# Routing list build: lots unrolled over a three-deep ring, with one-hot lane work shared by Pool, ACT and DVE and the token number folded into the lane factor

A Trainium2 kernel in raw Bass, reviewed for correctness before it was run.

## The reference

~~~python
import numpy as np
import jax
import jax.numpy as jnp
def _softmax(x, axis=-1):
    return jax.nn.softmax(x, axis=axis)
def _gelu(x):
    return jax.nn.gelu(x, approximate=True)
def _silu(x):
    return jax.nn.silu(x)
def _sigmoid(x):
    return jax.nn.sigmoid(x)
def _layernorm(x, axis=-1, eps=1e-05):
    m = jnp.mean(x, axis=axis, keepdims=True)
    v = jnp.var(x, axis=axis, keepdims=True)
    return (x - m) / jnp.sqrt(v + eps)
def _scatter_add(tgt, idx, src, axis=0):
    return tgt.at[idx].add(src)
def _segment_sum(src, seg, n):
    return jax.ops.segment_sum(src, seg, n)
kernel_name = 'mk_seq_postln_d1_jaxref_r4_27f0d5'
def setup_inputs(seed: int=0):
    np.random.seed(seed)
    _w = jnp.asarray
    def _L0_attn_setup():
        import jax, jax.numpy as jnp
        import numpy as np
        HEAD_DIM = 64
        ROPE_BASE = 10000.0
        def _rope(y):
            B, H, T, hd = y.shape
            theta = jnp.exp(jnp.log(ROPE_BASE) * jnp.arange(hd // 2, dtype=jnp.float32) / hd)
            args = jnp.arange(T, dtype=jnp.float32)[:, None] * theta
            c, s = (jnp.cos(args), jnp.sin(args))
            y2 = y.reshape(B, H, T, hd // 2, 2)
            x0, x1 = (y2[..., 0], y2[..., 1])
            return jnp.stack([x0 * c - x1 * s, x0 * s + x1 * c], axis=-1).reshape(B, H, T, hd)
        key = jax.random.key(seed)
        ks = jax.random.split(key, 5)
        B, T, D = (2, 512, 256)
        scale = 1.0 / np.sqrt(D)
        return {'x': jax.random.normal(ks[0], (B, T, D), dtype=jnp.float32), 'wq': jax.random.normal(ks[1], (D, D), dtype=jnp.float32) * scale, 'wk': jax.random.normal(ks[2], (D, D), dtype=jnp.float32) * scale, 'wv': jax.random.normal(ks[3], (D, D), dtype=jnp.float32) * scale, 'wo': jax.random.normal(ks[4], (D, D), dtype=jnp.float32) * scale}
    _L0_attn_in = _L0_attn_setup()
    def _L0_ffn_setup():
        import jax, jax.numpy as jnp
        import numpy as np
        E, G, TOPK = (32, 16, 2)
        HID, INTER, A_INTER = (256, 512, 128)
        CAP_FACTOR = 1.25
        SCALE = 0.05
        def _stats(x):
            mean = x.mean(-1, keepdims=True)
            std = jnp.std(x, axis=-1, keepdims=True, ddof=1)
            mn = x.min(-1, keepdims=True)
            mx = x.max(-1, keepdims=True)
            l2 = jnp.linalg.norm(x, axis=-1, keepdims=True)
            sp = (jnp.abs(x) < 1e-06).astype(x.dtype).mean(-1, keepdims=True)
            return jnp.concatenate([mean, std, mn, mx, l2, sp], -1)
        key = jax.random.key(seed)
        ks = jax.random.split(key, 8)
        B, N = (4, 256)
        s = lambda k, shape, sc: jax.random.normal(k, shape, jnp.float32) * sc
        return {'x': jax.random.normal(ks[0], (B, N, HID), jnp.float32), 'r1_w': s(ks[1], (HID // 2, HID + 6), 0.02), 'r1_b': jnp.zeros((HID // 2,), jnp.float32), 'r2_w': s(ks[2], (E, HID // 2), 0.02), 'w_up': s(ks[3], (E, 2 * INTER, HID), 0.02), 'w_down': s(ks[4], (E, HID, INTER), 0.02), 'a_up': s(ks[5], (G, 2 * A_INTER, HID), 0.02), 'a_down': s(ks[6], (G, HID, A_INTER), 0.02)}
    _L0_ffn_in = _L0_ffn_setup()
    _d = {'L0_attn_x': _L0_attn_in['x'], 'L0_attn_wq': _L0_attn_in['wq'], 'L0_attn_wk': _L0_attn_in['wk'], 'L0_attn_wv': _L0_attn_in['wv'], 'L0_attn_wo': _L0_attn_in['wo'], 'L0_ffn_r1_w': _L0_ffn_in['r1_w'], 'L0_ffn_r1_b': _L0_ffn_in['r1_b'], 'L0_ffn_r2_w': _L0_ffn_in['r2_w'], 'L0_ffn_w_up': _L0_ffn_in['w_up'], 'L0_ffn_w_down': _L0_ffn_in['w_down'], 'L0_ffn_a_up': _L0_ffn_in['a_up'], 'L0_ffn_a_down': _L0_ffn_in['a_down']}
    _x0 = _d['L0_attn_x']
    _d['L0_attn_x'] = jax.random.normal(jax.random.fold_in(jax.random.key(seed), 1), (4, 2048, 256), dtype=_x0.dtype)
    del _x0
    return _d
def reference(L0_attn_x, L0_attn_wq, L0_attn_wk, L0_attn_wv, L0_attn_wo, L0_ffn_r1_w, L0_ffn_r1_b, L0_ffn_r2_w, L0_ffn_w_up, L0_ffn_w_down, L0_ffn_a_up, L0_ffn_a_down):
    def _L0_attn_ref(x, wq, wk, wv, wo):
        import jax, jax.numpy as jnp
        import numpy as np
        HEAD_DIM = 64
        ROPE_BASE = 10000.0
        def _rope(y):
            B, H, T, hd = y.shape
            theta = jnp.exp(jnp.log(ROPE_BASE) * jnp.arange(hd // 2, dtype=jnp.float32) / hd)
            args = jnp.arange(T, dtype=jnp.float32)[:, None] * theta
            c, s = (jnp.cos(args), jnp.sin(args))
            y2 = y.reshape(B, H, T, hd // 2, 2)
            x0, x1 = (y2[..., 0], y2[..., 1])
            return jnp.stack([x0 * c - x1 * s, x0 * s + x1 * c], axis=-1).reshape(B, H, T, hd)
        B, T, D = x.shape
        hd = HEAD_DIM
        H = D // hd
        qk_scale = hd ** (-0.25)
        def split_heads(y):
            return y.reshape(B, T, H, hd).transpose(0, 2, 1, 3)
        q = split_heads(x @ wq.T) * qk_scale
        k = split_heads(x @ wk.T) * qk_scale
        v = split_heads(x @ wv.T)
        q, k = (_rope(q), _rope(k))
        mask = jnp.where(jnp.tril(jnp.ones((T, T), dtype=bool)), 0.0, -jnp.inf).astype(x.dtype)
        energy = jnp.einsum('bhtd,bhld->bhtl', q, k) + mask
        attn = jax.nn.softmax(energy, axis=-1)
        out = jnp.einsum('bhtl,bhld->bhtd', attn, v)
        out = out.transpose(0, 2, 1, 3).reshape(B, T, D)
        return out @ wo.T
    def _L0_ffn_ref(x, r1_w, r1_b, r2_w, w_up, w_down, a_up, a_down):
        import jax, jax.numpy as jnp
        import numpy as np
        E, G, TOPK = (32, 16, 2)
        HID, INTER, A_INTER = (256, 512, 128)
        CAP_FACTOR = 1.25
        SCALE = 0.05
        def _stats(x):
            mean = x.mean(-1, keepdims=True)
            std = jnp.std(x, axis=-1, keepdims=True, ddof=1)
            mn = x.min(-1, keepdims=True)
            mx = x.max(-1, keepdims=True)
            l2 = jnp.linalg.norm(x, axis=-1, keepdims=True)
            sp = (jnp.abs(x) < 1e-06).astype(x.dtype).mean(-1, keepdims=True)
            return jnp.concatenate([mean, std, mn, mx, l2, sp], -1)
        B, N, C = x.shape
        xf = x.reshape(-1, C)
        T = xf.shape[0]
        cap = int(CAP_FACTOR * T / E)
        ri = jnp.concatenate([xf, _stats(xf)], -1)
        h = jax.nn.gelu(ri @ r1_w.T + r1_b, approximate=False)
        probs = jax.nn.softmax(h @ r2_w.T, -1)
        topp, topi = jax.lax.top_k(probs, TOPK)
        wnorm = topp / topp.sum(-1, keepdims=True)
        eids = jnp.arange(E)
        hit = topi[..., None] == eids
        routed = hit.any(1)
        Wc = jnp.where(hit, wnorm[..., None], 0.0).sum(1)
        score = jnp.where(routed, probs, -jnp.inf)
        idx = jnp.argsort(-score, axis=0)[:cap].T
        valid = jnp.take_along_axis(routed.T, idx, 1)
        w = jnp.take_along_axis(Wc.T, idx, 1) * valid
        xe = xf[idx]
        up = jnp.einsum('eci,eji->ecj', xe, w_up)
        gate, upv = jnp.split(up, 2, axis=-1)
        hact = jax.nn.silu(gate) * upv
        ye = jnp.einsum('ecj,eoj->eco', hact, w_down)
        out = jnp.zeros((T, C), xf.dtype).at[idx.reshape(-1)].add((w[..., None] * ye).reshape(-1, C))
        Wmask = jnp.zeros((T, E), xf.dtype).at[idx, eids[:, None]].add(w)
        gw = SCALE * Wmask.reshape(T, G, E // G).sum(-1)
        aup = jnp.einsum('tc,gjc->tgj', xf, a_up)
        ag, av = jnp.split(aup, 2, axis=-1)
        ah = jax.nn.silu(ag) * av
        ay = jnp.einsum('tgj,goj->tgo', ah, a_down)
        out = out + jnp.einsum('tg,tgo->to', gw, ay)
        return out.reshape(B, N, C)
    x = L0_attn_x
    x = _layernorm(x + _L0_attn_ref(x, L0_attn_wq, L0_attn_wk, L0_attn_wv, L0_attn_wo), axis=-1)
    x = _layernorm(x + _L0_ffn_ref(x, L0_ffn_r1_w, L0_ffn_r1_b, L0_ffn_r2_w, L0_ffn_w_up, L0_ffn_w_down, L0_ffn_a_up, L0_ffn_a_down), axis=-1)
    return x
_drawn_inputs = setup_inputs
def setup_inputs(seed=0):
    import zlib
    import numpy as np
    out = dict(_drawn_inputs(seed))
    spreads = {'L0_ffn_r1_b': (0.0, 0.8)}
    factors = {'L0_ffn_r1_w': 5.906,
     'L0_ffn_r2_w': 5.839,
     'L0_ffn_w_up': 5.828,
     'L0_ffn_w_down': 5.841,
     'L0_ffn_a_up': 8.0,
     'L0_ffn_a_down': 8.0}
    for name, (base, spread) in spreads.items():
        noise = np.random.default_rng([zlib.crc32(name.encode()), seed]).standard_normal(out[name].shape)
        drawn = base * np.exp(spread * noise) if base else spread * noise
        out[name] = jnp.asarray(drawn.astype(out[name].dtype))
    for name, factor in factors.items():
        out[name] = (out[name] * factor).astype(out[name].dtype)
    return out
~~~

## The kernel before

This version passed the check below.

Parts that the change does not touch are left out, as marked.

~~~python
from contextlib import ExitStack
import numpy as np
import concourse.bass as bass
from concourse import mybir
P = 128
HEADS = 4
HD = 64
D = 256
HID = 128
NSTAT = 6
E = 32
TOPK = 2
GROUPS = 16
INTER = 512
A_INTER = 128
ADAPT_SCALE = 0.05
LN_EPS = 1e-5
SPARSE_EPS = 1e-6
MASKED = -1e30
DROPPED = float(1 << 20)
THETA = (
    0x3F800000, 0x3F93CFE5, 0x3FAAB0D4, 0x3FC51C50, 0x3FE39EA9, 0x40036CF5, 0x4017C496, 0x402F4244,
# ... lines 23 to 26 left out
ALU = mybir.AluOpType
ACT = mybir.ActivationFunctionType
AX = mybir.AxisListType
# ... lines 30 to 37 left out
ONE = 1
AHEAD = 4
PROBS_RING = 8
PT_RING = 4
CH = 512
def raw(ap):
    return ap.bitcast(F32)
ROUNDS = (
# ... lines 46 to 55 left out
PROJECTION = ("qt", "kt", "proj", "v", "rope", "xt", "dup")
# ... lines 57 to 120 left out
def attention(nc, dram, NB, NT):
    order, units, chunks, banks, products_at, early, late = attention_slots(NB, NT)
    CHUNKS = len(chunks)
    first_chunk = np.concatenate([[0], np.cumsum(banks)]).tolist()
    COUNT = NB * NT
    FIRST = NT + 4
# ... lines 127 to 158 left out
    with ExitStack() as ctx:
        def sb(name, shape, dt=F32):
            return ctx.enter_context(nc.sbuf_tensor(name, shape, dt))
        def sem(name):
            return ctx.enter_context(nc.semaphore(name))
        s_ps = ctx.enter_context(nc.psum_tensor("scores_ps", [P, AHEAD, CH], F32))
        t_ps = ctx.enter_context(nc.psum_tensor("probs_t_ps", [P, 2, CH], F32))
        o_ps = ctx.enter_context(nc.psum_tensor("out_ps", [P, HEADS, HD], F32))
        m_ps = ctx.enter_context(nc.psum_tensor("misc_ps", [P, CH], F32))
# ... lines 168 to 289 left out
        def _(pe):
            for semaphore in (values_done, scores_ready, probs_turned, attn_turned, x1_turned, kt_turned):
                pe.sem_inc(semaphore, ONE)
            def three(out, parts_l, parts_r, start=True, stop=True):
                for n, (a, b) in enumerate(((0, 0), (0, 1), (1, 0))):
                    mm = pe.matmul(out, parts_l(a), parts_r(b), start=start and n == 0, stop=stop and n == 2)
                return mm
            def project(out, ring, cols):
                for c in range(2):
                    mm = three(out, lambda a: x_t_parts[:, ring, a, c, :], lambda b: w_qkv[:, b, c, cols],
                               start=c == 0, stop=c == 1)
                return mm
            def turn_heads(out, first):
                for h in range(HEADS):
                    mm = pe.transpose(out[:, h * P:(h + 1) * P],
# ... lines 305 to 307 left out
            pe.wait_ge(masks_set, 3)
            def first_project(n, r, start=False):
                pe.wait_ge(xt_split, n + 1)
                if not start:
# ... lines 312 to 328 left out
            reads, user = [], [None]
            def claim(who, semaphore, value, beside=None):
                if user[0] != beside or beside is None:
                    while reads:
# ... lines 333 to 336 left out
            def scores(g):
# ... lines 338 to 345 left out
                out = s_ps[:, g % AHEAD, 0:hi - lo]
                pe.wait_ge(exp_done, ONE + max(g - AHEAD + 1, 0))
                diagonal = c == banks[u] - 1
                for part_ in range(2):
# ... lines 350 to 389 left out
            def step(kind, k):
# ... lines 391 to 422 left out
                elif kind == "hidden" and k % 2:
# ... lines 424 to 428 left out
                    three(out, lambda a: w_r1s[:, a, :], lambda b: x1_ts[:, b].rearrange("p a b -> p (a b)"),
                          start=False).then_inc(hid_done, 1)
            for g in range(AHEAD):
                scores(g)
# ... lines 433 to 436 left out
        def _(act):
            for semaphore in (exp_done, hid_copied, qk_copied, v_copied, q_copied, probs_copied[1]):
                act.sem_inc(semaphore, ONE)
            def upper_xt(n, r, loaded, start=False):
                act.wait_ge(xt_loaded[r], loaded)
                if not start:
# ... lines 443 to 451 left out
            def copy_roped(n):
                act.wait_ge(roped_ready, n + 1)
                act.copy(roped[:, :, 1], roped[:, :, 0]).then_inc(roped_twice, 1)
            def copy_qt(out_ps, n, cols):
                act.wait_ge(qt_turned, n + 1)
                act.copy(q_t[:, :, cols], out_ps.rearrange("p (h d) -> p h d", h=HEADS)).then_inc(q_copied, 1)
            def copy_kt(out_ps, n, cols):
                act.wait_ge(kt_turned, ONE + n + 1)
                act.copy(k_st[:, :, cols], out_ps.rearrange("p (h d) -> p h d", h=HEADS)).then_inc(k_upper, 1)
            def first_project(n, r, t, start=False):
                if start:
                    act.wait_ge(qk_proj, 1)
# ... lines 464 to 466 left out
                copy_v(s_ps[:, 2 + r, 0:D], n, t)
            def first_turned(n, cols):
                copy_qt(t_ps[:, 0, :], n, cols)
                copy_kt(t_ps[:, 1, :], n, cols)
# ... lines 471 to 485 left out
            def exp(g):
# ... lines 487 to 489 left out
                if c == 0:
                    act.wait_ge(max_ready, u + 1)
                    if h == 0 and m >= 2:
                        act.wait_ge(sums_read, ONE + m - 1)
                act.wait_ge(probs_turned, ONE + max(g - PROBS_RING + 1, 0))
                act.activation(probs[:, g % PROBS_RING, 0:hi - lo], s_ps[:, g % AHEAD, 0:hi - lo], ACT.Exp,
                               bias=neg_max[:, u % 8:u % 8 + 1], accum_out=sums[:, m % 2, h, c:c + 1])\
                   .then_inc(exp_done, 1)
            def copy(g):
                lo, hi = keys(g)
                act.wait_ge(probs_turned, ONE + g + 1)
                act.wait_ge(values_done, ONE + max(g - PT_RING + 1, 0))
                act.copy(probs_t[:, g % PT_RING, 0:hi - lo], t_ps[:, g % 2, 0:hi - lo]).then_inc(probs_copied[1], 1)
            unit_end = [g - c + banks[u] for g, (u, c) in enumerate(chunks)]
# ... lines 504 to 512 left out
            def split_q(m):
                act.wait_ge(scores_ready, ONE + first_chunk[HEADS * max(m - 1, 0)])
                act.wait_ge(q_copied, ONE + nth_projected[order[m]] + 1)
                act.copy(q_parts[:, m % 2, 0], q_t[:, :, cols(*order[m])]).then_inc(q_upper, 1)
            def step(kind, k):
                if kind == "q_split":
# ... lines 519 to 536 left out
                elif kind == "stats":
# ... lines 538 to 540 left out
                    act.activation(squares[:], row, ACT.Square, accum_out=powers_of[:, 1:2])
                    act.activation(absolute[:], row, ACT.Abs).then_inc(abs_ready, 1)
                elif kind == "x1t_read":
                    act.wait_ge(x1_turned, ONE + k + 1)
# ... lines 545 to 559 left out
        def _(dve):
            for semaphore in (attn_ready, resid_done, k_lower, probs_copied[0], sums_read, rope_mul):
                dve.sem_inc(semaphore, ONE)
            dve.memset(power[:, 0:1], -0.5).then_inc(consts_set, 1)
            dve.memset(power[:, 1:3], 0.5).then_inc(consts_set, 1)
# ... lines 565 to 574 left out
            dve.tensor_tensor(w_r1s[:, 1, :], src, raw(w_r1s[:, 0, :]), ALU.subtract).then_inc(weights_split, 1)
            def lower_k(out_ps, n, cols):
                dve.wait_ge(k_upper, n + 1)
                low = k_st[HD:P, :, cols]
# ... lines 579 to 607 left out
            def copy(g):
                lo, hi = keys(g)
                dve.wait_ge(probs_turned, ONE + g + 1)
                dve.wait_ge(values_done, ONE + max(g - PT_RING + 1, 0))
                dve.tensor_copy(probs_t[:, g % PT_RING, 0:hi - lo], t_ps[:, g % 2, 0:hi - lo])\
                   .then_inc(probs_copied[0], 1)
# ... lines 614 to 618 left out
            def step(kind, k):
# ... lines 620 to 627 left out
                elif kind == "norm":
# ... lines 629 to 631 left out
                    dve.tensor_tensor(attn[:, r].rearrange("p (h d) -> p h d", h=HEADS), o_ps[:],
                                      norm_by[:, r].to_broadcast([P, HEADS, HD]), ALU.mult).then_inc(attn_ready, 1)
                elif kind == "ot_read":
                    dve.wait_ge(attn_upper, k + 1)
# ... lines 636 to 645 left out
                elif kind == "ln":
# ... lines 647 to 649 left out
                    dve.drain()
                    dve.tensor_scalar(mean_var[:, 2:3], mean_var[:, 1:2], LN_EPS, None, ALU.add).then_inc(var_ready, 1)
                elif kind == "x1":
                    dve.wait_ge(rstd_ready, k + 1)
# ... lines 654 to 685 left out
        def _(pool):
            pool.sem_inc(stats_ready, ONE)
            for m in (ident, ident_b, causal):
                pool.memset(m[:], 0.0).then_inc(consts_set, 1)
            wait(pool, consts_set, 6, pool_passed)
            for m in (ident, ident_b):
                pool.affine_select(out=m[:], in_=m[:], compare_op=ALU.not_equal, fill=1.0, base=0,
# ... lines 693 to 695 left out
            def lower_xt(n, r):
                wait(pool, xt_upper, n + 1, pool_passed)
                pool.tensor_tensor(x_t_parts[:, r, 1], x_t[:, r], raw(x_t_parts[:, r, 0]), ALU.subtract)\
                    .then_inc(xt_split, 1)
# ... lines 700 to 741 left out
def chunk_owner(banks, c, u):
    if banks == 1:
        return u % 2
    return 0 if c == 0 else 1
def route(nc, dram, NTT, cap, slot_token, slot_weight, w_raw, w_loaded):
    G = P // E
    TG = NTT // G
    N = TG * P
    SL = slot_token.shape[2]
    COLS = E * SL
    BITS = 30
    LOT = 8
    LOTS = NTT * TOPK // LOT
    assert TG % 4 == 0 and NTT % 16 == 0 and N <= 4096
    with ExitStack() as ctx:
        def sb(name, shape, dt=F32):
            return ctx.enter_context(nc.sbuf_tensor(name, shape, dt))
        def sem(name):
            return ctx.enter_context(nc.semaphore(name))
        ps = [ctx.enter_context(nc.psum_tensor(f"route_ps{b}", [P, 512], F32)) for b in range(8)]
        full = [P, TG, G, E]
        prob, work, hit1, hit2, routed = (sb(n, full) for n in ("prob", "work", "hit1", "hit2", "routed"))
        key_t, above, equal, count = (sb(n, [P, N]) for n in ("key_t", "above", "equal", "count"))
        one = [P, TG, G]
        best1, best2, best_w, total = (sb(n, one) for n in ("best1", "best2", "best_w", "total"))
        gate = sb("gate", [P, TG, G, TOPK])
        dest, dest_hi, dest_lo = (sb(n, [P, TG, G, TOPK]) for n in ("dest", "dest_hi", "dest_lo"))
        dest_i, hi_i, lo_i = (sb(n, [P, TG, G, TOPK], I32) for n in ("dest_i", "hi_i", "lo_i"))
        token1 = sb("token1", one)
        rank_e = sb("rank_e", [P, E])
        w_r2 = sb("w_r2", [P, E])
        b_r1 = sb("b_r1", [P, 1])
        ident = sb("ident2", [P, P])
        same_e = sb("same_e", [P, P])
        before_g = sb("before_g", [P, P])
        lane_hot = sb("lane_hot", [P, 2, LOT, P])
        lane_off = sb("lane_off", [P, 2, P])
        lane_at = sb("lane_at", [P, 2, LOT])
        col_eq = sb("col_eq", [P, 2, LOT, COLS])
        col_hot = sb("col_hot", [P, 2, LOT, 2, COLS])
        unit = sb("unit", [P, 1])
        hpre = sb("hpre", [P, NTT * P])
        key_b = sb("key_b", [P, N], BF16)
        passed_b = sb("passed_b", [P, N], BF16)
        iota_p = sb("iota_p", [P, P])
        iota_c = sb("iota_c", [P, COLS])
        thr = sb("thr", [P, 1])
        cand = sb("cand", [P, 1])
        dropped = sb("dropped", [P, 1], I32)
        cnt = sb("cnt", [P, 4])
        cnt_r = sb("cnt_r", [P, 2], F32R)
        same_r = sb("same_r", [P, P], F32R)
        need = sb("need", [P, 1])
        offset = sb("offset", [P, 1])
        base_e = sb("base_e", [P, 1])
        base_i = sb("base_i", [P, 1], I32)
        empty = sb("empty", [P, COLS])
        tok_f = sb("tok_f", [P, COLS])
        loaded, consts, cleared = sem("route_loaded"), sem("route_consts"), sem("route_cleared")
        gelu_done, logits_done, shifted, exped = sem("gelu_done"), sem("logits_done"), sem("shifted"), sem("exped")
        hid_loaded = [sem(f"hid_loaded{b}") for b in range(NTT // 16)]
        key_ready, key_turned, key_copied = sem("key_ready"), sem("key_turned"), sem("key_copied")
        counted, summed = sem("counted"), sem("summed")
        slots_ready, slots_turned = sem("slots_ready"), sem("slots_turned")
        dest_ready, lane_copied, lane_even, lane_odd = sem("dest_ready"), sem("lane_copied"), sem("lane_even"), sem("lane_odd")
        col_ready, listed = sem("col_ready"), sem("listed")
        LISTED, ODD = 2, LOT // 2 + 1
        def at(tensor, n, width=1):
            return tensor[:].rearrange("p a b c -> p (a b c)")[:, bass.ds(n, width)]
        pool_passed, sp_passed = sem("pool_passed_b"), sem("sp_passed_b")
        block = ctx.enter_context(nc.Block())
        @block.sync
        def _(sp):
            sp.dma_start(w_r2[:], dram["w_r2"]).then_inc(loaded, 16)
            sp.dma_start(b_r1[:], dram["b_r1"]).then_inc(loaded, 16)
            for b in range(NTT // 16):
                for g in range(G):
                    part = slice((g * TG + 4 * b) * P, (g * TG + 4 * b + 4) * P)
                    sp.dma_start(hpre[:, part], dram["hidden"][:, part]).then_inc(hid_loaded[b], 16)
            for e in range(2):
                load_weights(sp, dram, w_raw, w_loaded, e, 0, e)
        @block.gpsimd
        def _(pool):
            pool.memset(ident[:], 0.0).then_inc(cleared, 1)
            pool.memset(same_e[:], 0.0).then_inc(cleared, 1)
            pool.memset(before_g[:], 0.0).then_inc(cleared, 1)
            wait(pool, cleared, 3, pool_passed)
            pool.affine_select(out=ident[:], in_=ident[:], compare_op=ALU.not_equal, fill=1.0, base=0,
                               pattern=[[-1, P]], channel_multiplier=1).then_inc(consts, 1)
            pool.iota(iota_p[:], [[1, P]], base=0, channel_multiplier=0,
                      allow_small_or_imprecise_dtypes=True).then_inc(consts, 1)
            pool.iota(iota_c[:], [[1, COLS]], base=0, channel_multiplier=0,
                      allow_small_or_imprecise_dtypes=True).then_inc(consts, 1)
            pool.iota(rank_e[:], [[-1, E]], base=E, channel_multiplier=0,
                      allow_small_or_imprecise_dtypes=True).then_inc(consts, 1)
            pool.iota(token1[:], [[P, TG], [N, G]], base=1, channel_multiplier=1,
                      allow_small_or_imprecise_dtypes=True).then_inc(consts, 1)
            pool.iota(base_i[:], [[0, 1]], base=0, channel_multiplier=1).then_inc(consts, 1)
            n = 3
            for m, ds_ in ((same_e, range(1 - G, G)), (before_g, range(1, G))):
                for d in ds_:
                    wait(pool, cleared, n, pool_passed)
                    pool.affine_select(out=m[:], in_=m[:], compare_op=ALU.not_equal, fill=1.0, base=-d * E,
                                       pattern=[[1, P]], channel_multiplier=-1).then_inc(cleared, 1)
                    n += 1
            pool.sem_inc(lane_copied, ONE)
            wait(pool, dest_ready, 1, pool_passed)
            def lanes(b, r):
                wait(pool, listed, LISTED + b - 1, pool_passed)
                wait(pool, lane_odd, ODD + (LOT // 2) * (b - 1), pool_passed)
                pool.tensor_copy(lane_at[:, r], at(dest_lo, LOT * b, LOT)).then_inc(lane_copied, 1)
                wait(pool, lane_copied, ONE + b + 1, pool_passed)
                for n in range(0, LOT, 2):
                    pool.tensor_scalar(lane_hot[:, r, n, :], iota_p[:], lane_at[:, r, n:n + 1], None, ALU.is_equal)\
                        .then_inc(lane_even, 1)
            with pool.Fori(0, LOTS // 2) as j:
                for r in range(2):
                    lanes(2 * j + r, r)
        CLEARED = 3 + (2 * G - 1) + (G - 1)
        @block.scalar
        def _(act):
            act.wait_ge(loaded, 32)
            for b in range(NTT // 16):
                act.wait_ge(hid_loaded[b], 16 * G)
                for g in range(G):
                    part = hpre[:, (g * TG + 4 * b) * P:(g * TG + 4 * b + 4) * P]
                    act.activation(part, part, ACT.Gelu, bias=b_r1[:]).then_inc(gelu_done, 1)
            act.sem_inc(lane_odd, ODD)
            act.wait_ge(shifted, NTT // 16)
            flat = prob[:].rearrange("p a b c -> p (a b c)")
            act.activation(flat, flat, ACT.Exp).then_inc(exped, 1)
            def lanes(b, r):
                act.wait_ge(lane_copied, ONE + b + 1)
                act.wait_ge(listed, LISTED + b - 1)
                for n in range(1, LOT, 2):
                    h = n // 2 % 2
                    act.activation(lane_off[:, h], iota_p[:], ACT.Abs, scale=-1.0, bias=lane_at[:, r, n:n + 1])
                    act.drain()
                    act.activation(lane_hot[:, r, n, :], lane_off[:, h], ACT.Relu, scale=-1.0, bias=unit[:])\
                       .then_inc(lane_odd, 1)
            with act.Fori(0, LOTS // 2) as j:
                for r in range(2):
                    lanes(2 * j + r, r)
        @block.tensor
        def _(pe):
            pe.wait_ge(loaded, 32)
            for b in range(NTT // 16):
                pe.wait_ge(gelu_done, G * (b + 1))
                for a in range(16):
                    q = 16 * b + a
                    tile = (q % G) * TG + q // G
                    mm = pe.matmul(ps[b][:, a * E:(a + 1) * E], hpre[:, tile * P:(tile + 1) * P], w_r2[:],
                                   start=True, stop=True)
                mm.then_inc(logits_done, 1)
            pe.wait_ge(consts, 1)
# ... lines 897 to 901 left out
                    mm.then_inc(key_turned, 1)
            pe.wait_ge(cleared, CLEARED)
            with pe.Fori(0, BITS) as i:
                pe.wait_ge(counted, i + 1)
                pe.matmul(ps[0][:, 0:2], same_r[:], cnt_r[:], start=True, stop=True).then_inc(summed, 1)
            for n, (m, c) in enumerate(((same_e, 1), (before_g, 2), (before_g, 3))):
                pe.wait_ge(counted, BITS + 1 + n)
                pe.matmul(ps[1 + n][:, 0:1], m[:], cnt[:, c:c + 1], start=True, stop=True).then_inc(summed, 1)
            pe.wait_ge(slots_ready, 1)
            for j in range(TG):
                mm = pe.transpose(ps[4 + j // 4][:, (j % 4) * P:(j % 4 + 1) * P], count[:, j * P:(j + 1) * P], ident[:])
            mm.then_inc(slots_turned, 1)
            def lists(b, r, first=False, last=False):
                pe.wait_ge(col_ready, b + 1)
                for n in range(LOT):
                    if n % 2:
                        pe.wait_ge(lane_odd, ODD + LOT // 2 * b + n // 2 + 1)
                    else:
                        pe.wait_ge(lane_even, LOT // 2 * b + n // 2 + 1)
                    mm = pe.matmul(ps[0][:, 0:2 * COLS], lane_hot[:, r, n, :], col_hot[:, r, n].rearrange("p a b -> p (a b)"),
                                   start=first and n == 0, stop=last and n == LOT - 1, skip_group_check=True)
                mm.then_inc(listed, 1)
            pe.sem_inc(listed, LISTED)
            lists(0, 0, first=True)
            lists(1, 1)
            with pe.Fori(1, LOTS // 2 - 1) as j:
                for r in range(2):
                    lists(2 * j + r, r)
            lists(LOTS - 2, 0)
            lists(LOTS - 1, 1, last=True)
        @block.vector
        def _(dve):
            def bc(x):
                return x[:].rearrange("p a b -> p (a b)").unsqueeze(2).to_broadcast([P, NTT, E])
            def rows(x):
                return x[:].rearrange("p a b c -> p (a b) c")
            m1 = best1[:].rearrange("p a b -> p (a b)")
            for b in range(NTT // 16):
                dve.wait_ge(logits_done, b + 1)
                logits = ps[b][:].rearrange("p (a e) -> p a e", e=E)
                dve.tensor_reduce(m1[:, 16 * b:16 * (b + 1)], logits, AX.X, ALU.max)
                dve.drain()
# ... lines 944 to 978 left out
            dve.drain()
            dve.reciprocal(total[:], total[:])
            dve.drain()
            dve.tensor_tensor(gate[:, :, :, 0], best1[:], total[:], ALU.mult)
            dve.tensor_tensor(gate[:, :, :, 1], best2[:], total[:], ALU.mult)
            dve.tensor_copy(base_e[:], base_i[:])
            dve.memset(thr[:], 0.0)
            for c in range(TG // 4):
                dve.wait_ge(key_turned, c + 1)
                dve.tensor_copy(key_t[:, c * 512:(c + 1) * 512], ps[4 + c][:])
            dve.drain()
            dve.tensor_copy(key_b[:], key_t[:].bitcast(BF16).rearrange("p (n a) -> p n a", a=2)[:, :, 1])
            dve.memset(unit[:], 1.0)
            dve.memset(raw(cnt_r[:, 1:2]), 0.0)
            dve.wait_ge(cleared, CLEARED)
            dve.drain()
            dve.tensor_copy(same_r[:], same_e[:])
            dve.tensor_scalar(cand[:].bitcast(I32), thr[:].bitcast(I32), 1 << (BITS - 1), None, ALU.bitwise_or)
            dve.drain()
            for i in range(BITS):
                bit = BITS - 1 - i
                keys_, passed = (key_b, passed_b[:]) if bit >= 16 else \
                    (key_t, work[:].rearrange("p a b c -> p (a b c)")[:, 0:N])
                dve.tensor_scalar(passed, keys_[:], cand[:], None, ALU.is_ge, ALU.add,
                                  accum_out=cnt_r[:, 0:1]).then_inc(counted, 1)
# ... lines 1004 to 1036 left out
            dve.drain()
            dve.scalar_tensor_tensor(count[:], count[:], offset[:], above[:], ALU.add, ALU.mult).then_inc(slots_ready, 1)
            dve.wait_ge(slots_turned, 1)
            for c in range(TG // 4):
# ... lines 1041 to 1043 left out
                dve.tensor_tensor(rows(work), rows(hit), rows(prob), ALU.mult)
                dve.drain()
                dve.tensor_reduce(dest[:, :, :, k], work[:], AX.X, ALU.add)
                dve.drain()
            dve.tensor_scalar(dest_i[:], dest[:], -1.0, None, ALU.add)
            dve.drain()
            dve.tensor_scalar(hi_i[:], dest_i[:], 7, None, ALU.arith_shift_right)
            dve.tensor_scalar(lo_i[:], dest_i[:], P - 1, None, ALU.bitwise_and)
            dve.drain()
            dve.tensor_copy(dest_hi[:], hi_i[:])
            dve.tensor_copy(dest_lo[:], lo_i[:]).then_inc(dest_ready, 1)
            dve.drain()
            def columns(b, r):
                full_lot = [P, LOT // TOPK, TOPK, COLS]
                eq = col_eq[:, r].rearrange("p (q k) c -> p q k c", k=TOPK)
                cols = iota_c[:].unsqueeze(1).to_broadcast([P, LOT, COLS])
                dve.tensor_tensor(col_eq[:, r], cols, at(dest_hi, LOT * b, LOT).unsqueeze(2).to_broadcast([P, LOT, COLS]),
                                  ALU.is_equal)
                dve.drain()
                dve.wait_ge(listed, LISTED + b - 1)
                q = LOT // TOPK
                tok = token1[:].rearrange("p a b -> p (a b)")[:, bass.ds(q * b, q)]
                dve.tensor_tensor(col_hot[:, r, :, 0, :].rearrange("p (q k) c -> p q k c", k=TOPK), eq,
                                  tok.unsqueeze(2).unsqueeze(3).to_broadcast(full_lot), ALU.mult)
                dve.tensor_tensor(col_hot[:, r, :, 1, :], col_eq[:, r],
                                  at(gate, LOT * b, LOT).unsqueeze(2).to_broadcast([P, LOT, COLS]), ALU.mult)\
                   .then_inc(col_ready, 1)
            with dve.Fori(0, LOTS // 2) as j:
                for r in range(2):
                    columns(2 * j + r, r)
            dve.wait_ge(listed, LISTED + LOTS)
            dve.tensor_scalar(empty[:], ps[0][:, 0:COLS], 0.0, DROPPED, ALU.is_equal, ALU.mult)
            dve.tensor_copy(slot_weight[:].rearrange("p a b -> p (a b)"), ps[0][:, COLS:2 * COLS])
            dve.drain()
            dve.scalar_tensor_tensor(tok_f[:], ps[0][:, 0:COLS], -1.0, empty[:], ALU.add, ALU.add)
            dve.drain()
            dve.tensor_copy(slot_token[:].rearrange("p a b -> p (a b)"), tok_f[:])
UP = 2 * 2 * INTER
DOWN = INTER // P * D
AUP = 2 * 2 * A_INTER
ADOWN = D
W = UP + DOWN + AUP + ADOWN
def load_weights(sp, dram, w_raw, w_loaded, e, group, r):
    sp.dma_start(w_raw[:, r, 0:UP + DOWN], dram["w_expert"][e]).then_inc(w_loaded[r], 16)
    sp.dma_start(w_raw[:, r, UP + DOWN:], dram["w_adapter"][group]).then_inc(w_loaded[r], 16)
def experts(nc, dram, T, cap, slot_token, slot_weight, w_raw, w_loaded):
    SL = slot_token.shape[2]
    slots = [min(P, cap - t * P) for t in range(SL)]
    PAIRS = INTER // P + 1
    PART = W // PAIRS
    assert W % PAIRS == 0 and SL >= 2
    with ExitStack() as ctx:
        def sb(name, shape, dt=F32):
            return ctx.enter_context(nc.sbuf_tensor(name, shape, dt))
        def sem(name):
            return ctx.enter_context(nc.semaphore(name))
        up_ps = ctx.enter_context(nc.psum_tensor("up_ps", [P, 2, 2, 512], F32))
        y_ps = ctx.enter_context(nc.psum_tensor("y_ps", [P, 2, 512], F32))
        x_ps = ctx.enter_context(nc.psum_tensor("x_ps", [P, 2, 512], F32))
# ... lines 1103 to 1132 left out
        def ring(e, r):
            return (e - r) // 2
        def lists(tensor, e):
            return tensor[:, bass.ds(e, 1), :].rearrange("p a b -> p (a b)")
        @block.sync
        def _(sp):
            with sp.Fori(1, E // 2) as i:
                for r in range(2):
                    wait(sp, w_split, PAIRS * (2 * i + r - 1), sp_passed)
                    load_weights(sp, dram, w_raw, w_loaded, 2 * i + r, i, r)
        @block.gpsimd
        def _(pool):
            pool.memset(ident[:], 0.0).then_inc(cleared, 1)
            pool.memset(rows[:], 0.0).then_inc(cleared, 1)
            wait(pool, cleared, 2, pool_passed)
            pool.affine_select(out=ident[:], in_=ident[:], compare_op=ALU.not_equal, fill=1.0, base=0,
                               pattern=[[-1, P]], channel_multiplier=1).then_inc(ident_set, 1)
            def gather(e, r, free):
                if free:
                    wait(pool, xe_turned, e - 1, pool_passed)
                    wait(pool, gathered[r], 16 * SL * ring(e, r), pool_passed)
                pool.tensor_copy(token_in[:, r, :], lists(slot_token, e)).then_inc(listed_in, 1)
                wait(pool, listed_in, e + 1, pool_passed)
                for t, n in enumerate(slots):
                    pool.indirect_dma_start(
                        out=rows[0:n, r, t, :], out_offset=None, in_=dram["x1"],
                        in_offset=bass.IndirectOffsetOnAxis(ap=token_in[0:n, r, t:t + 1], axis=0),
                        bounds_check=T - 1, oob_is_err=False).then_inc(gathered[r], 16)
            def stage(e, r, free):
                if free:
                    wait(pool, scattered, 16 * SL * (e - 1), pool_passed)
                    wait(pool, out_ready, SL * (e - 1), pool_passed)
                pool.tensor_copy(token[:, r, :], lists(slot_token, e)).then_inc(staged, 1)
                pool.tensor_copy(weight[:, r, :], lists(slot_weight, e)).then_inc(staged, 1)
            def scatter(e, r):
                wait(pool, staged, 2 * e + 2, pool_passed)
                wait(pool, scattered, 16 * SL * e, pool_passed)
                for t, n in enumerate(slots):
                    wait(pool, out_ready, SL * e + t + 1, pool_passed)
                    pool.indirect_dma_start(
                        out=dram["acc"], out_offset=bass.IndirectOffsetOnAxis(ap=token[0:n, r, t:t + 1], axis=0),
                        in_=out[0:n, r, t, :], in_offset=None, bounds_check=T - 1, oob_is_err=False,
                        compute_op=ALU.add).then_inc(scattered, 16)
            def body(e, r, first, ahead):
                if ahead:
                    gather(e + 2, r, True)
# ... lines 1179 to 1187 left out
            for r in range(2):
                body(E - 2 + r, r, first=False, ahead=False)
            wait(pool, scattered, 16 * SL * E, pool_passed)
        @block.tensor
        def _(pe):
# ... lines 1193 to 1220 left out
            def down(e, r):
# ... lines 1222 to 1227 left out
                for t, p in order:
                    if p == 0:
                        pe.wait_ge(out_ready, SL * e + max(t - 1, 0))
                    pe.wait_ge(h_split, PAIRS * e + p + 1)
                    mm = add(t, p)
                    if p == PAIRS - 1:
                        mm.then_inc(down_done, 1)
            def body(e, r, first, last):
                up(e, r)
                if not last:
# ... lines 1238 to 1240 left out
            pairs_of_experts(pe, body)
        def columns(tensor, p):
            return tensor[:, p * PART:(p + 1) * PART]
        @block.scalar
        def _(act):
            def upper_w(e, r, p):
                act.copy(columns(w[:, r, 0], p), columns(w_raw[:, r], p)).then_inc(w_upper, 1)
            def upper_x(e):
                act.wait_ge(xe_turned, e + 1)
# ... lines 1250 to 1253 left out
            upper_x(0)
            def body(e, r, first, last):
                if not last:
                    act.wait_ge(w_loaded[1 - r], 32 * (ring(e + 1, 1 - r) + 1))
# ... lines 1258 to 1270 left out
                for t, n in enumerate(slots):
# ... lines 1272 to 1276 left out
                    act.activation(out[0:n, r, t, :], y_ps[0:n, t % 2, 0:D], ACT.Copy,
                                   scale=weight[0:n, r, t:t + 1]).then_inc(out_ready, 1)
            pairs_of_experts(act, body)
        @block.vector
        def _(dve):
# ... lines 1282 to 1291 left out
            lower_x(0)
            def body(e, r, first, last):
                for p in range(PAIRS):
                    ring_p = (PAIRS * r + p) % 2
# ... lines 1296 to 1299 left out
                    dve.scalar_tensor_tensor(h[:, ring_p], silu[:, ring_p], factor, up_ps[:, ring_p, 1, 0:cap],
                                             ALU.mult, ALU.mult).then_inc(h_done, 1)
                    if not last:
                        lower_w(e + 1, 1 - r, p)
# ... lines 1304 to 1309 left out
def last_norm(nc, acc, out, NTT):
    A = 4
    RING = 5
    N = NTT // A
    src, dst = (x.rearrange("(n a p) d -> n p a d", a=A, p=P) for x in (acc, out))
    assert N >= RING
    with ExitStack() as ctx:
        def sb(name, shape, dt=F32):
            return ctx.enter_context(nc.sbuf_tensor(name, shape, dt))
        def sem(name):
            return ctx.enter_context(nc.semaphore(name))
# ... lines 1321 to 1335 left out
        def _(sp):
            def store(n):
                wait(sp, normed, n + 1, sp_passed)
                sp.dma_start(dst[n], y[:, n % RING]).then_inc(stored[n % RING], 16)
            for n in range(N):
# ... lines 1341 to 1345 left out
            for r in range(RING):
                sp.wait_ge(stored[r], 16 * len(range(r, N, RING)))
        @block.gpsimd
        def _(pool):
            pool.memset(power[:], -0.5).then_inc(power_set, 1)
            wait(pool, power_set, 1, pool_passed)
            for n in range(N):
                wait(pool, var_ready, n + 1, pool_passed)
                pool.tensor_tensor(rstd[:, n % RING], var[:, n % RING], power[:], ALU.pow).then_inc(rstd_ready, 1)
        @block.scalar
# ... lines 1356 to 1366 left out
        def _(dve):
            def moments(n):
# ... lines 1369 to 1375 left out
                dve.drain()
                dve.tensor_scalar(var[:, r].unsqueeze(2), mean_var[:, r, :, 1:2], LN_EPS, None, ALU.add).then_inc(var_ready, 1)
            def shifts(n):
                r = n % RING
                dve.wait_ge(rstd_ready, n + 1)
                dve.scalar_tensor_tensor(shift[:, r].unsqueeze(2), mean_var[:, r, :, 0:1], -1.0, rstd[:, r].unsqueeze(2),
                                         ALU.mult, ALU.mult).then_inc(shift_ready, 1)
            for n in range(N + 1):
                if n < N:
# ... lines 1385 to 1387 left out
def build(nc, dram, out, NB, NT):
    NTT = NB * NT
    T = NTT * P
    cap = 5 * T // (4 * E)
    SL = -(-cap // P)
    for name in ("x1", "acc"):
        dram[name] = nc.dram_tensor(f"{name}_rows", (T, D), F32).ap()
    dram["hidden"] = nc.dram_tensor("hidden_cols", (HID, T), F32).ap()
    with ExitStack() as ctx:
        slot_token = ctx.enter_context(nc.sbuf_tensor("slot_token", [P, E, SL], I32))
        slot_weight = ctx.enter_context(nc.sbuf_tensor("slot_weight", [P, E, SL], F32))
        w_loaded = [ctx.enter_context(nc.semaphore(f"w_loaded{r}")) for r in range(2)]
        attention(nc, dram, NB, NT)
        w_raw = ctx.enter_context(nc.sbuf_tensor("w_raw", [P, 2, W], F32))
# ... lines 1402 to 1413 left out
def kernel(**inputs):
# ... lines 1415 to 1418 left out
    NB, S, _ = x.shape
    NT = S // P
# ... lines 1421 to 1437 left out
    dram = {k[3:]: nc.dram_tensor(k, v.shape, F32, kind="ExternalInput").ap() for k, v in arrays.items()}
    out = nc.dram_tensor("out_rows_dram", (NB * S, D), F32, kind="ExternalOutput").ap()
# ... lines 1440 to 1443 left out
~~~

## The change

The change speeds up the last part of `route`, where one-hot matmuls scatter token numbers and gate weights into the slot lists. The hardware loops become sixteen unrolled lots over a ring of three, and each lot's eight lane one-hots are split among Pool (2), ACT (3) and DVE (3), read straight from `dest_lo`. The token number moves into `lane_hot`, so the first half of `col_hot` is a plain equality mask and `col_eq` and `lane_at` disappear. The weight comes out multiplied by the token number and is divided back at the end through `tok_one`.

~~~diff
--- before.py
+++ after.py
@@ -750,8 +750,10 @@
     SL = slot_token.shape[2]
     COLS = E * SL
     BITS = 30
     LOT = 8
+    LOT_RING = 3
+    POOL_LANES, ACT_LANES, DVE_LANES = (0, 3), (2, 5, 7), (1, 4, 6)
     LOTS = NTT * TOPK // LOT
     assert TG % 4 == 0 and NTT % 16 == 0 and N <= 4096
     with ExitStack() as ctx:
         def sb(name, shape, dt=F32):
@@ -773,14 +775,13 @@
         b_r1 = sb("b_r1", [P, 1])
         ident = sb("ident2", [P, P])
         same_e = sb("same_e", [P, P])
         before_g = sb("before_g", [P, P])
-        lane_hot = sb("lane_hot", [P, 2, LOT, P])
+        lane_hot = sb("lane_hot", [P, LOT_RING, LOT, P])
         lane_off = sb("lane_off", [P, 2, P])
-        lane_at = sb("lane_at", [P, 2, LOT])
-        col_eq = sb("col_eq", [P, 2, LOT, COLS])
-        col_hot = sb("col_hot", [P, 2, LOT, 2, COLS])
-        unit = sb("unit", [P, 1])
+        col_hot = sb("col_hot", [P, LOT_RING, LOT, 2, COLS])
+        token_neg = sb("token_neg", one)
+        tok_one = sb("tok_one", [P, COLS])
         hpre = sb("hpre", [P, NTT * P])
         key_b = sb("key_b", [P, N], BF16)
         passed_b = sb("passed_b", [P, N], BF16)
         iota_p = sb("iota_p", [P, P])
@@ -802,13 +803,14 @@
         hid_loaded = [sem(f"hid_loaded{b}") for b in range(NTT // 16)]
         key_ready, key_turned, key_copied = sem("key_ready"), sem("key_turned"), sem("key_copied")
         counted, summed = sem("counted"), sem("summed")
         slots_ready, slots_turned = sem("slots_ready"), sem("slots_turned")
-        dest_ready, lane_copied, lane_even, lane_odd = sem("dest_ready"), sem("lane_copied"), sem("lane_even"), sem("lane_odd")
+        dest_ready, lane_pool, lane_act = sem("dest_ready"), sem("lane_pool"), sem("lane_act")
         col_ready, listed = sem("col_ready"), sem("listed")
-        LISTED, ODD = 2, LOT // 2 + 1
-        def at(tensor, n, width=1):
-            return tensor[:].rearrange("p a b c -> p (a b c)")[:, bass.ds(n, width)]
+        def at(tensor, n):
+            return tensor[:].rearrange("p a b c -> p (a b c)")[:, n:n + 1]
+        def token_of(tensor, n):
+            return tensor[:].rearrange("p a b -> p (a b)")[:, n // TOPK:n // TOPK + 1]
         pool_passed, sp_passed = sem("pool_passed_b"), sem("sp_passed_b")
         block = ctx.enter_context(nc.Block())
         @block.sync
         def _(sp):
@@ -843,21 +845,16 @@
                     wait(pool, cleared, n, pool_passed)
                     pool.affine_select(out=m[:], in_=m[:], compare_op=ALU.not_equal, fill=1.0, base=-d * E,
                                        pattern=[[1, P]], channel_multiplier=-1).then_inc(cleared, 1)
                     n += 1
-            pool.sem_inc(lane_copied, ONE)
-            wait(pool, dest_ready, 1, pool_passed)
-            def lanes(b, r):
-                wait(pool, listed, LISTED + b - 1, pool_passed)
-                wait(pool, lane_odd, ODD + (LOT // 2) * (b - 1), pool_passed)
-                pool.tensor_copy(lane_at[:, r], at(dest_lo, LOT * b, LOT)).then_inc(lane_copied, 1)
-                wait(pool, lane_copied, ONE + b + 1, pool_passed)
-                for n in range(0, LOT, 2):
-                    pool.tensor_scalar(lane_hot[:, r, n, :], iota_p[:], lane_at[:, r, n:n + 1], None, ALU.is_equal)\
-                        .then_inc(lane_even, 1)
-            with pool.Fori(0, LOTS // 2) as j:
-                for r in range(2):
-                    lanes(2 * j + r, r)
+            pool.wait_ge(dest_ready, 1)
+            for b in range(LOTS):
+                r = b % LOT_RING
+                if b >= LOT_RING:
+                    pool.wait_ge(listed, b - LOT_RING + 1)
+                for n in POOL_LANES:
+                    pool.tensor_scalar(lane_hot[:, r, n, :], iota_p[:], at(dest_lo, LOT * b + n),
+                                       token_of(token1, LOT * b + n), ALU.is_equal, ALU.mult).then_inc(lane_pool, 1)
         CLEARED = 3 + (2 * G - 1) + (G - 1)
         @block.scalar
         def _(act):
             act.wait_ge(loaded, 32)
@@ -865,24 +862,22 @@
                 act.wait_ge(hid_loaded[b], 16 * G)
                 for g in range(G):
                     part = hpre[:, (g * TG + 4 * b) * P:(g * TG + 4 * b + 4) * P]
                     act.activation(part, part, ACT.Gelu, bias=b_r1[:]).then_inc(gelu_done, 1)
-            act.sem_inc(lane_odd, ODD)
             act.wait_ge(shifted, NTT // 16)
             flat = prob[:].rearrange("p a b c -> p (a b c)")
             act.activation(flat, flat, ACT.Exp).then_inc(exped, 1)
-            def lanes(b, r):
-                act.wait_ge(lane_copied, ONE + b + 1)
-                act.wait_ge(listed, LISTED + b - 1)
-                for n in range(1, LOT, 2):
-                    h = n // 2 % 2
-                    act.activation(lane_off[:, h], iota_p[:], ACT.Abs, scale=-1.0, bias=lane_at[:, r, n:n + 1])
+            act.wait_ge(dest_ready, 1)
+            for b in range(LOTS):
+                r = b % LOT_RING
+                if b >= LOT_RING:
+                    act.wait_ge(listed, b - LOT_RING + 1)
+                for h, n in enumerate(ACT_LANES):
+                    act.activation(lane_off[:, h % 2], iota_p[:], ACT.Abs, scale=-1.0, bias=at(dest_lo, LOT * b + n))
                     act.drain()
-                    act.activation(lane_hot[:, r, n, :], lane_off[:, h], ACT.Relu, scale=-1.0, bias=unit[:])\
-                       .then_inc(lane_odd, 1)
-            with act.Fori(0, LOTS // 2) as j:
-                for r in range(2):
-                    lanes(2 * j + r, r)
+                    act.activation(lane_hot[:, r, n, :], lane_off[:, h % 2], ACT.Relu,
+                                   scale=token_of(token_neg, LOT * b + n), bias=token_of(token1, LOT * b + n))\
+                       .then_inc(lane_act, 1)
         @block.tensor
         def _(pe):
             pe.wait_ge(loaded, 32)
             for b in range(NTT // 16):
@@ -910,26 +905,20 @@
             pe.wait_ge(slots_ready, 1)
             for j in range(TG):
                 mm = pe.transpose(ps[4 + j // 4][:, (j % 4) * P:(j % 4 + 1) * P], count[:, j * P:(j + 1) * P], ident[:])
             mm.then_inc(slots_turned, 1)
-            def lists(b, r, first=False, last=False):
+            for b in range(LOTS):
+                r = b % LOT_RING
                 pe.wait_ge(col_ready, b + 1)
-                for n in range(LOT):
-                    if n % 2:
-                        pe.wait_ge(lane_odd, ODD + LOT // 2 * b + n // 2 + 1)
-                    else:
-                        pe.wait_ge(lane_even, LOT // 2 * b + n // 2 + 1)
+                for n in DVE_LANES + ACT_LANES + POOL_LANES:
+                    if n in POOL_LANES:
+                        pe.wait_ge(lane_pool, len(POOL_LANES) * b + POOL_LANES.index(n) + 1)
+                    elif n in ACT_LANES:
+                        pe.wait_ge(lane_act, len(ACT_LANES) * b + ACT_LANES.index(n) + 1)
                     mm = pe.matmul(ps[0][:, 0:2 * COLS], lane_hot[:, r, n, :], col_hot[:, r, n].rearrange("p a b -> p (a b)"),
-                                   start=first and n == 0, stop=last and n == LOT - 1, skip_group_check=True)
+                                   start=b == 0 and n == DVE_LANES[0], stop=b == LOTS - 1 and n == POOL_LANES[-1],
+                                   skip_group_check=True)
                 mm.then_inc(listed, 1)
-            pe.sem_inc(listed, LISTED)
-            lists(0, 0, first=True)
-            lists(1, 1)
-            with pe.Fori(1, LOTS // 2 - 1) as j:
-                for r in range(2):
-                    lists(2 * j + r, r)
-            lists(LOTS - 2, 0)
-            lists(LOTS - 1, 1, last=True)
         @block.vector
         def _(dve):
             def bc(x):
                 return x[:].rearrange("p a b -> p (a b)").unsqueeze(2).to_broadcast([P, NTT, E])
@@ -987,9 +976,9 @@
                 dve.wait_ge(key_turned, c + 1)
                 dve.tensor_copy(key_t[:, c * 512:(c + 1) * 512], ps[4 + c][:])
             dve.drain()
             dve.tensor_copy(key_b[:], key_t[:].bitcast(BF16).rearrange("p (n a) -> p n a", a=2)[:, :, 1])
-            dve.memset(unit[:], 1.0)
+            dve.tensor_scalar(token_neg[:], token1[:], -1.0, None, ALU.mult)
             dve.memset(raw(cnt_r[:, 1:2]), 0.0)
             dve.wait_ge(cleared, CLEARED)
             dve.drain()
             dve.tensor_copy(same_r[:], same_e[:])
@@ -1052,33 +1041,31 @@
             dve.drain()
             dve.tensor_copy(dest_hi[:], hi_i[:])
             dve.tensor_copy(dest_lo[:], lo_i[:]).then_inc(dest_ready, 1)
             dve.drain()
-            def columns(b, r):
-                full_lot = [P, LOT // TOPK, TOPK, COLS]
-                eq = col_eq[:, r].rearrange("p (q k) c -> p q k c", k=TOPK)
+            for b in range(LOTS):
+                r = b % LOT_RING
+                if b >= LOT_RING:
+                    dve.wait_ge(listed, b - LOT_RING + 1)
+                his, gates = (x[:].rearrange("p a b c -> p (a b c)")[:, LOT * b:LOT * (b + 1)].unsqueeze(2)
+                              .to_broadcast([P, LOT, COLS]) for x in (dest_hi, gate))
                 cols = iota_c[:].unsqueeze(1).to_broadcast([P, LOT, COLS])
-                dve.tensor_tensor(col_eq[:, r], cols, at(dest_hi, LOT * b, LOT).unsqueeze(2).to_broadcast([P, LOT, COLS]),
-                                  ALU.is_equal)
-                dve.drain()
-                dve.wait_ge(listed, LISTED + b - 1)
-                q = LOT // TOPK
-                tok = token1[:].rearrange("p a b -> p (a b)")[:, bass.ds(q * b, q)]
-                dve.tensor_tensor(col_hot[:, r, :, 0, :].rearrange("p (q k) c -> p q k c", k=TOPK), eq,
-                                  tok.unsqueeze(2).unsqueeze(3).to_broadcast(full_lot), ALU.mult)
-                dve.tensor_tensor(col_hot[:, r, :, 1, :], col_eq[:, r],
-                                  at(gate, LOT * b, LOT).unsqueeze(2).to_broadcast([P, LOT, COLS]), ALU.mult)\
-                   .then_inc(col_ready, 1)
-            with dve.Fori(0, LOTS // 2) as j:
-                for r in range(2):
-                    columns(2 * j + r, r)
-            dve.wait_ge(listed, LISTED + LOTS)
+                dve.tensor_tensor(col_hot[:, r, :, 0, :], cols, his, ALU.is_equal)
+                for n in DVE_LANES:
+                    dve.tensor_scalar(lane_hot[:, r, n, :], iota_p[:], at(dest_lo, LOT * b + n),
+                                      token_of(token1, LOT * b + n), ALU.is_equal, ALU.mult)
+                dve.drain()
+                dve.tensor_tensor(col_hot[:, r, :, 1, :], col_hot[:, r, :, 0, :], gates, ALU.mult).then_inc(col_ready, 1)
+            dve.wait_ge(listed, LOTS)
             dve.tensor_scalar(empty[:], ps[0][:, 0:COLS], 0.0, DROPPED, ALU.is_equal, ALU.mult)
-            dve.tensor_copy(slot_weight[:].rearrange("p a b -> p (a b)"), ps[0][:, COLS:2 * COLS])
+            dve.tensor_scalar(tok_one[:], ps[0][:, 0:COLS], 1.0, None, ALU.max)
             dve.drain()
             dve.scalar_tensor_tensor(tok_f[:], ps[0][:, 0:COLS], -1.0, empty[:], ALU.add, ALU.add)
             dve.drain()
             dve.tensor_copy(slot_token[:].rearrange("p a b -> p (a b)"), tok_f[:])
+            dve.reciprocal(tok_one[:], tok_one[:])
+            dve.drain()
+            dve.tensor_tensor(slot_weight[:].rearrange("p a b -> p (a b)"), ps[0][:, COLS:2 * COLS], tok_one[:], ALU.mult)
 UP = 2 * 2 * INTER
 DOWN = INTER // P * D
 AUP = 2 * 2 * A_INTER
 ADOWN = D
~~~

## The check

The check is the build for the chip, then a run in the instruction-level simulator with its race detector on. The run must end, and the outputs must be finite and agree with the reference within bounds. The ways it can end:

A. it passes
B. a data race: two accesses to the same memory (SBUF, PSUM or DRAM) that nothing orders, a PSUM bank conflict among them
C. a semaphore race: a wait that different increments can meet, or an increment or clear that is not ordered with a wait and can change what the wait sees
D. deadlock or hang: instructions wait on each other for ever, whether the build finds the cycle, the simulator stops, or the run times out
E. NaN or inf turns up in an output or on the way
F. wrong values: finite, but they differ from the reference by more than the check allows
G. a read of memory that was never written or still holds another tile's data, or an access out of bounds
H. the build refuses the kernel: no space, an operand or instruction that the hardware rules do not allow, or a check of the builder such as low-precision accumulation
I. the chip stops the program with an error

## The review, before the run

Sizes: NTT=64, G=4, TG=16, cap=320, SL=3, COLS=96, LOTS=16.

**ACT scratch `lane_off`, the least trusted place.** Only ACT writes and reads it.
- The old code handled lanes 1, 3, 5, 7 with `h = n // 2 % 2`, which gives buffers 0, 1, 0, 1. Each overwrite of a buffer therefore had a later `act.drain()` between it and the buffer's last reader, across lots too.
- The new code runs `for h, n in enumerate(ACT_LANES)` over three lanes with `lane_off[:, h % 2]`, giving 0, 1, 0 and then 0, 1, 0.
- Inside a lot this is sound, because lane 5's drain lies between the first Relu and the third Abs.
- At a lot boundary, the Relu for lane 7 reads `lane_off[:, 0]`. The next lot's Abs for lane 2 overwrites the same 512 bytes per partition, and the only drain comes after that Abs.
- No semaphore covers the pair. From lot 0 to lots 1 and 2 there is no wait at all. From lot 3 on, `act.wait_ge(listed, b - LOT_RING + 1)` proves only lot b-3 finished, not the Relu of lot b-1.
- The values probably survive, since ScalarE's queue is FIFO. A detector that orders same-engine instructions only by a drain or semaphore will report a write after a read.
- The earlier code suggests this matters. It kept two copies of `lane_off` and of the DVE-private `col_eq`, and it drained after `tensor_reduce(dest..., work[:])` before `work` is rewritten.

**Ring of `lane_hot` and `col_hot`.** Every writer waits for `listed >= b-2` from b=3, which is the completion of lot b-3. PE increments `listed` once per lot on its last matmul. Safe.

**Producers to PE.**
- DVE lanes and the equality mask are drained before the instruction that increments `col_ready`, so `wait_ge(col_ready, b + 1)` covers both.
- `lane_pool` rises by 2 per lot, with waits at 2b+1 and 2b+2.
- `lane_act` rises by 3 per lot, with waits at 3b+1 to 3b+3.
- Both index orders match the producers' orders.
- The final DVE wait is 16 against 16 increments. No cycle found.

**Constants.**
- `iota_p` and `token1` come from Pool. DVE already reads `base_i`, the last of the six `consts`, before the list loop, so it must have waited for all six in a part not shown.
- `dest_ready` carries that order to ACT and back to Pool.
- `token_neg` is written by DVE long before `dest_ready`, with drains after it. Safe.

**Pool waits.** `pool.wait_ge` replaces the helper `wait(pool, ..., pool_passed)`. The helper is not shown, but the plain form is legal and no two waits are adjacent. Slight doubt.

**PSUM.** The order is (1,4,6,2,5,7,0,3). `start` falls on lane 1 of lot 0 and `stop` on lane 3 of lot 15, so both are at the ends. The output is 192 fp32 columns, within one bank. The first matmul writes all 192 columns, so later ones accumulate correctly. Each DVE instruction at the end has only one PSUM tensor input.

**Indices and numerics.**
- `token_of` uses n//2 over `[TG, G]`, matching `dest_lo` over `[TG, G, TOPK]`.
- ACT computes relu(t - t·d), exactly t at d=0 and zero for d≥1.
- Dropped entries have hi=-1 and match no column.
- The token list stays an exact integer below 2^24. The weight becomes (t·g)·(1/t), off only by fp32 rounding.
- Empty slots give max(0,1)=1 and weight 0.
- The final `tok_one` chain is drained at each dependence.

**Space and operands.** `lane_hot` grows by 4 KiB, while the larger `col_hot` balances the removed `col_eq`. The total is about 184 KiB per partition, below the roughly 208 KiB that the Trainium skill's SBUF page gives as usable. Both pointer scalars in each `tensor_scalar` are fp32.

Chances: A 36%, B 47%, C 3%, D 2%, E 1%, F 4%, G 2%, H 4%, I 1%.

Forecast: B

## The result

The version failed with a data race.

~~~text
RaceCondition: Single-core race (core 0)
WRITE(lane_off) without proper synchronization with prior op READ(lane_off) which is Activation instruction #1879, but this WRITE is only synchronized with Activation instructions through #1878.
Prior Instruction I-22305 : ACT Activation out=[dt.float32@lane_hot_set+896:[[3072, 128], [1, 128]]] in=[dt.float32@lane_off_set:[[256, 128], [1, 128]], dt.float32@token1_set+3:[[64, 128], [1, 1]], dt.float32@token_neg_set+3:[[64, 128], [1, 1]], 0] func=ActivationFunctionType.Relu  update:S[lane_act]++1
Current Instruction I-22306 : ACT Activation out=[dt.float32@lane_off_set:[[256, 128], [1, 128]]] in=[dt.float32@iota_p_set:[[128, 128], [1, 128]], dt.float32@dest_lo_set+10:[[128, 128], [1, 1]], -1, 0] func=ActivationFunctionType.Abs 
~~~

## The repair

A later version passed the same check. Against the failing version:

~~~diff
--- before.py
+++ after.py
@@ -865,19 +865,20 @@
                     act.activation(part, part, ACT.Gelu, bias=b_r1[:]).then_inc(gelu_done, 1)
             act.wait_ge(shifted, NTT // 16)
             flat = prob[:].rearrange("p a b c -> p (a b c)")
             act.activation(flat, flat, ACT.Exp).then_inc(exped, 1)
             act.wait_ge(dest_ready, 1)
             for b in range(LOTS):
                 r = b % LOT_RING
                 if b >= LOT_RING:
                     act.wait_ge(listed, b - LOT_RING + 1)
-                for h, n in enumerate(ACT_LANES):
+                for n in ACT_LANES:
+                    h = len(ACT_LANES) * b + ACT_LANES.index(n)
                     act.activation(lane_off[:, h % 2], iota_p[:], ACT.Abs, scale=-1.0, bias=at(dest_lo, LOT * b + n))
                     act.drain()
                     act.activation(lane_hot[:, r, n, :], lane_off[:, h % 2], ACT.Relu,
                                    scale=token_of(token_neg, LOT * b + n), bias=token_of(token1, LOT * b + n))\
                        .then_inc(lane_act, 1)
         @block.tensor
         def _(pe):
             pe.wait_ge(loaded, 32)
             for b in range(NTT // 16):
~~~

## Why

**The fault.** ACT builds each of its one-hots in two steps. An Abs writes `lane_off[:, h % 2]`, then `act.drain()`, then a Relu reads it into `lane_hot`. The pair of buffers is chosen by `for h, n in enumerate(ACT_LANES):`, where `ACT_LANES` is `(2, 5, 7)`.

An enumeration of three lanes restarts in every lot, so `h % 2` runs 0, 1, 0 and then 0, 1, 0 again. The last lane of one lot and the first lane of the next use the same buffer.

**Why reuse inside a lot is ordered.** Lanes 2 and 7 share buffer 0. Between lane 2's Relu and lane 7's Abs comes lane 5 with its drain, which retires lane 2's Relu.

**Why the lot boundary is not.** The ACT order there is: Abs of lane 7, drain, Relu of lane 7, Abs of the next lot's lane 2, drain. The drain before lane 7's Relu covers only earlier work. The drain after the next Abs comes too late. No drain stands between that Relu's read and that Abs's write.

From lot 3 on there is `act.wait_ge(listed, b - LOT_RING + 1)`. It proves only that PE finished lot b-3, so it does not cover the Relu of lot b-1.

**Matching the message.**
- The prior instruction writes `lane_hot_set+896`. With ring slot 0, 896 = 7 · 128, which is lane 7. It reads `token1_set+3`, and (8·0 + 7) // 2 = 3, so it is lot 0.
- The current instruction reads `dest_lo_set+10`, and 10 = 8·1 + 2, so it is lane 2 of lot 1.
- Both address `lane_off_set` with no offset, which is buffer 0.
- The tool says the write is synchronized "only" through #1878, while the Relu is #1879. That fits a last drain placed just before the Relu.

So the first conflict is at the first lot boundary. With 16 lots there are 15 boundaries of this shape; the run stopped at the first.

**Why the earlier version passed.** It used lanes 1, 3, 5, 7 with `h = n // 2 % 2`, which gives 0, 1, 0, 1. An even number of lanes per lot keeps the alternation across the boundary. Moving to three lanes broke it.

**The repair.** `h = len(ACT_LANES) * b + ACT_LANES.index(n)` counts lanes over all lots. Lot 0 has h = 0, 1, 2 and lot 1 has h = 3, 4, 5. Lane 2 of lot 1 now writes buffer 1, last read by lane 5 of lot 0, and lane 7's drain lies between them. Every reuse is two lanes apart with one drain between, at every boundary.

This cures the ordering and does not merely silence the check: no drain or wait was added, and the existing drains now cover each reuse. The change to `for n in ACT_LANES:` only makes room for the new definition of `h`. The Abs and Relu lines are unchanged, and no other part of the kernel was touched. The ring of three, the PE order and the folded token number therefore stand as they were.

A second `act.drain()` at the end of each lot should also have ordered the pair, at the cost of one more drain per lot (not run).

**What is not settled.** The failing run shows no output values, so it does not tell whether they would have been right.

## On a chip

Probably only the checker objects, but nothing shown measures this case. The Trainium skill's PSUM page says the ScalarE queue is strict FIFO, so the later Abs should write each element after the earlier Relu has read it; that is an inference, since the stale-data cases the skill pages report measuring on VectorE and ScalarE without a wait are reads after writes, not a write after a read.

## The review in hindsight

The review was right, and named the exact pair. The deciding step was to write out the buffer sequence across the lot boundary, "0, 1, 0 and then 0, 1, 0", and then look for a drain or wait between "the Relu for lane 7" and the next lot's Abs for lane 2.

It separated the sound reuse inside a lot from the unsound one at the boundary. It also ruled out the one wait inside ACT's lot loop by working out that `listed` from lot 3 on proves lot b-3 and not lot b-1. The tool's offsets, lane 7 of lot 0 against lane 2 of lot 1, are that pair.

The main remaining uncertainty was whether the detector orders a write after a read on one engine by program order. The review left 36% on a pass, and drew its evidence from the earlier code's two copies and drains. The passing repair also agrees with the areas it marked safe: the ring, the counts, the constants and the numerics.

## What to carry to other kernels

When the number of items per outer trip changes, recompute every `index % depth` buffer choice across the trip boundary, not only inside one trip. An index that restarts each trip keeps its alternation only if the item count is a multiple of the depth. For scratch private to one engine, find a drain, or a wait that covers the last reader, between that reader and the next writer: the race detector here did not accept same-engine program order for a write after a read. Counting items over all trips restored the distance here without adding a drain.
